# A change to a kernel

A Trainium2 kernel in raw Bass. Each change is traced through the code before it is run; then its result is given, and at the end why.

## The kernel

This version passes the check below. Parts that the changes do not touch are left out, as marked.

~~~python
from contextlib import ExitStack
import concourse.bass as bass
from concourse import mybir
ALU = mybir.AluOpType
ACT = mybir.ActivationFunctionType
AX = mybir.AxisListType
F32 = mybir.dt.float32
F32R = mybir.dt.float32r
I32 = mybir.dt.int32
P = 128
LN_EPS = 1e-5
RATE_EPS = 1e-4
# ... lines 13 to 17 left out
G4 = 4
LEAD = 12
AHEAD = 8
BACKS = 4
NUMBERS = 8
DEEP = 4
PTS = 8
class Region:
    def __init__(self, nc, start):
        self.nc, self.at = nc, start
    def place(self, name, shape, dtype=F32):
        size = 4
        for n in shape[1:]:
            size *= n
        start = (self.at + 31) // 32 * 32
        self.at = start + size
        assert self.at <= self.nc.sbuf_usable_end, (name, self.at)
        return self.nc.alloc_sbuf_tensor_at(name, shape, dtype, offset=start)
def timetable(B, TB, tiles_of, groups):
# ... lines 37 to 52 left out
    early = [("h2_stats", 0), ("h2_norm", 0), ("h2_turn", 0), ("rope", 0, 0, 0), ("rope", 0, 0, 1), ("hi", 0, 0), ("stack", 0, 0),
             ("rope", 0, 1, 0), ("rope", 0, 1, 1), ("hi", 0, 1), ("stack", 0, 1), ("v_mm", 0)]
    for wave in range(B + len(second) - 1):
        for k in reversed(range(len(second))):
            if 0 <= wave - k < B:
                plan.append((second[k], wave - k))
        if wave >= len(second):
            plan += early[:2]
            del early[:2]
    plan += early
    plan.append(("mid", 0))
    side = {}
    def at(tick, *stage):
        side.setdefault(max(tick, -LEAD), []).append(stage)
    units = B * G4
    for n in range(units):
        at(8 * n + 9 - LEAD, "turn_max", n)
        at(8 * n + 9 - LEAD, "send_max", n)
        for kt in range(TB):
            at(8 * n + 2 * kt + 3, "pv", n, kt)
# ... lines 73 to 102 stand in the diff
        if 0 <= tick < 32 * B:
            plan += [("score", 2 * tick), ("score", 2 * tick + 1)]
        plan += side.pop(tick, [])
    rest = [stage for tick in sorted(side) for stage in side[tick]]
    plan.append(("late", 0))
    nt = sum(tiles_of)
    sides = rest + [("sort", 1, k) for k in range(8)] + [("scatter", 1, t) for t in range(groups[1][0] * TB, groups[1][1] * TB)] + [("shift", b) for b in range(B)]
    back = [("gather", groups[0][0])]
    for b in range(*groups[0]):
        if b + 1 < groups[0][1]:
            back.append(("gather", b + 1))
        back += [("combine", b, 0), ("combine", b, 1), ("combine", b, 2), ("combine", b, 3)]
    for j in range(nt + AHEAD + 2):
        for lead, name in ((0, "load"), (AHEAD - 2, "turn"), (AHEAD - 1, "up"), (AHEAD, "hidden"), (AHEAD + 1, "down")):
            if 0 <= j - lead < nt:
                plan.append((name, j - lead))
# ... lines 119 to 125 left out
    for b in range(*groups[1]):
        plan += [("gather", b)]
    for b in range(*groups[1]):
        plan += [("combine", b, k) for k in range(4)]
    return plan
def adaln_block(nc, a, out):
    B, L, D = a["x"].shape
    TB = L // P
    NT = B * TB
    H = 16
    HD = D // H
    E, _, FF = a["W1"].shape
    NF = FF // P
    SCORE_SCALE = float(HD) ** -0.5
    GROUPS = ((0, B - 2), (B - 2, B))
    assert D == P and L == BANK and H == G4 * G4 and 3 * HD < 32
    tiles_of = [(K * L * (hi - lo) + E * (P - 1)) // P for lo, hi in GROUPS]
    order = [(n, j) for n, t in enumerate(tiles_of) for j in range(t)]
    x_tiles = a["x"].rearrange("b (i p) d -> b p i d", p=P)
    out_tiles = out.rearrange("b (i p) d -> b p i d", p=P)
    sorted_x = [nc.dram_tensor(f"sorted_x{n}", [t * P, D], F32).ap() for n, t in enumerate(tiles_of)]
    sorted_y = [nc.dram_tensor(f"sorted_y{n}", [t * P, D], F32).ap() for n, t in enumerate(tiles_of)]
    plan = timetable(B, TB, tiles_of, GROUPS)
    late = plan.index(("late", 0))
    mid_at = plan.index(("mid", 0))
    rates_at = plan.index(("rates", 0))
    turns, bank_of, uses, before_of, holder = {}, {}, [0] * 8, {}, {}
    for at, stage in enumerate(plan):
        name = stage[0]
        if at < rates_at:
            rings = {"x_turn": (0, 1, 2), "gate_mm": (3, 4, 5), "rows_mm": (6, 7), "fuse": (6,)}
        elif at < mid_at:
            rings = {"dt_mm": (0, 1), "decay": (2, 3), "y_mm": (4,), "o_mm": (5,)}
# ... lines 159 to 169 stand in the diff
            k = ring[turns.get(key, 0) % len(ring)]
            turns[key] = turns.get(key, 0) + 1
            uses[k] += 1
            bank_of[stage] = (k, uses[k])
            covered = (k, k + 1) if name == "max" else (k,)
            before_of[stage] = sorted({holder[i] for i in covered if i in holder})
            holder.update({i: bank_of[stage] for i in covered})
    nth, seen = {}, {}
    for stage in plan:
        seen[stage[0]] = seen.get(stage[0], 0) + 1
        nth[stage] = seen[stage[0]]
    with ExitStack() as scope:
        signals = {}
        def signal(name):
            if name not in signals:
                signals[name] = scope.enter_context(nc.semaphore(name))
            return signals[name]
        psum = scope.enter_context(nc.psum_tensor("psum", [P, 8, BANK], F32))
        written = [signal(f"bank{k}_written") for k in range(8)]
        read = [signal(f"bank{k}_read") for k in range(8)]
        def bank(*stage):
            return psum[:, bank_of[stage][0], :]
        def pair(*stage):
            return psum[:, bank_of[stage][0]:bank_of[stage][0] + 2, :]
        def bank_full(*stage):
            k, n = bank_of[stage]
            return written[k], n
        def bank_read(*stage):
            k, n = bank_of[stage]
            return read[k], n
        keep = Region(nc, nc.sbuf_base)
        X = keep.place("X", [P, NT, D])
        ident = keep.place("ident", [P, P])
        rows = keep.place("rows", [P, B, 4, D])
        SB, CB, GG, GBE = range(4)
        vec_names = ["b_dt", "A_log", "Dskip", "bq", "bq_rot", "bk", "bk_rot", "bv"]
        vecs = keep.place("vecs_sb", [P, len(vec_names)])
        row_names = ["bo", "g1", "be1", "g2", "be2"]
        row_pack = keep.place("row_pack_sb", [P, len(row_names) * D + 2 * E])
        rowc = row_pack[:, 0:len(row_names) * D].rearrange("p (n d) -> p n d", d=D)
        bg_row = row_pack[:, len(row_names) * D:len(row_names) * D + E]
        pri_row = row_pack[:, len(row_names) * D + E:len(row_names) * D + 2 * E]
        W_Q, W_QR, W_K, W_KR, W_V, W_O = range(6)
        widths = [6 * D, L, L, P, E, E * NF]
        consts = keep.place("consts_sb", [P, sum(widths)])
        Wqkv, cos_t, sin_t, before, Wg, b1c = (consts[:, sum(widths[:n]):sum(widths[:n + 1])] for n in range(len(widths)))
        Wqkv = Wqkv.rearrange("p (n d) -> p n d", d=D)
        b1c = b1c.rearrange("p (e f) -> p e f", f=NF)
        modc = keep.place("modc", [P, 2, B])
        negrate = keep.place("negrate", [P, 1])
        half = keep.place("half", [P, TB])
        attn_row = keep.place("attn_row", [P, D])
        ones = keep.place("ones", [P, P])
        tile_no = keep.place("tile_no_sb", [1, max(tiles_of)])
        hot = [keep.place(f"hot{k}", [P, E, NT]) for k in range(K)]
        share = [keep.place(f"share{k}", [P, NT]) for k in range(K)]
        slot_of = [keep.place(f"slot_of{k}", [P, NT], I32) for k in range(K)]
# ... lines 227 to 239 stand in the diff
        Wssm = ssm.place("Wssm", [P, 6, D])
        W_INU, W_GATE, W_STATE, W_DT, W_C, W_OUT = range(6)
        Wfused = ssm.place("Wfused", [P, 2, D])
        Wout_b = ssm.place("Wout_b", [P, B, D])
        rate3 = ssm.place("rate3", [P, 3])
        setup = Region(nc, ssm.at)
        dts = [ssm.place(f"dt_{i}", [P, L]) for i in range(DEEP)]
        eds = [ssm.place(f"ed_{i}", [P, L]) for i in range(DEEP)]
        first_pack = setup.place("first_pack_sb", [P, B + 6 * D])
        cT, wmod = first_pack[:, 0:B], first_pack[:, B:B + 6 * D].rearrange("c (n d) -> c n d", n=6)
        silu_c = setup.place("silu_c", [P, B])
        silu_cb = setup.place("silu_cb", [P, B, P])
        bv_b = setup.place("bv_b", [P, P])
        gates = setup.place("gates", [P, 2, B, D])
        gsign = setup.place("gsign", [P, 2, B, D])
        stats_a = setup.place("stats_a", [P, DEEP, TB, 6])
        mv_a = setup.place("mv_a", [P, DEEP, TB, 2])
        rstd_a = setup.place("rstd_a", [P, DEEP, TB])
        xn_a = setup.place("xn_a", [P, DEEP, TB, D])
        early_at = ssm.at
        early = Region(nc, early_at)
        vaug0 = early.place("vaug0", [P, TB, H, 32])
        h2T = early.place("h2T", [P, L])
        rope = [early.place(f"rope{i}", [P, L]) for i in range(2)]
        hi_of = [early.place(f"hi{n}", [P, L], F32R) for n in range(2)]
        lo_of = [early.place(f"lo{n}", [P, L], F32R) for n in range(2)]
        stats_b = early.place("stats_b", [P, 2, TB, 6])
        mv_b = early.place("mv_b", [P, 2, TB, 2])
        rstd_b = early.place("rstd_b", [P, 2, TB])
        constrow = early.place("constrow", [G4 * TB, 2, P])
        mid = Region(nc, rest_at)
        VW = 32
        vaug = [vaug0, mid.place("vaug1", [P, TB, H, VW])]
        PT = [mid.place(f"PT{i}", [P, L]) for i in range(PTS)]
        turned_x = mid.place("turned_x", [P, L])
        negmax = mid.place("negmax", [P, 2, G4 * TB])
        maxT = mid.place("maxT", [G4 * TB, 2, P], F32R)
        oT = mid.place("oT", [P, L])
        rsum = mid.place("rsum", [P, TB, G4])
        ao = mid.place("ao", [P, 2, TB, D])
        lg = mid.place("lg", [P, TB, E])
        t8 = mid.place("t8", [P, 2, TB, E])
        t1 = mid.place("t1", [P, 6, TB])
        NTG = max(h - l for l, h in GROUPS) * TB
        counts = mid.place("counts", [P, E * NTG])
        running = mid.place("running", [P, E * NTG])
        ranks = mid.place("ranks", [P, E * NTG])
        e8 = mid.place("e8", [P, 5, E])
        e8i = mid.place("e8i", [P, E], I32)
        picks = mid.place("picks", [P, NTG])
# ... lines 290 to 301 stand in the diff
        stats_c = end.place("stats_c", [P, 2, TB, 6])
        mv_c = end.place("mv_c", [P, 2, TB, 2])
        rstd_c = end.place("rstd_c", [P, 2, TB])
        assert end.at <= rest_at
        HI1, HI2, LO, MAXROW = 0, HD, 2 * HD, 3 * HD
        col = lambda name: vecs[:, vec_names.index(name):vec_names.index(name) + 1]
        row = lambda name: rowc[:, row_names.index(name), :]
        over_tiles = lambda ap: ap.unsqueeze(1).to_broadcast([P, TB, D])
        over_rows = lambda ap: ap.unsqueeze(1).to_broadcast([P, B, D])
        tiles = lambda t, b: t[:, b * TB:(b + 1) * TB, :]
        flat = lambda ap: ap.rearrange("p i d -> p (i d)")
        unit = lambda n: (n // G4, n % G4)
        def done(*stage):
            return nth[stage]
        def stacked(b, n):
            return 16 * 3 * G4 * (b // 2 + 1)
# ... lines 318 to 321 left out
        def stores_through(n):
            last = sum(tiles_of[:n + 1]) - 1
            return [stores_of(j) for j in range(last - 3, last + 1)]
# ... lines 325 to 328 left out
        def values(n, kt):
            return bank_full("pv", n, 0) if kt == TB - 1 else (signal("values_added"), (TB - 1) * n + kt + 1)
        scatters = [16 * K * TB * (hi - lo) for lo, hi in GROUPS]
        last_unit = B * G4 - 1
        def expert_number(numbers, engine, at):
            n, j = order[at]
            j0, nj = j // NUMBERS * NUMBERS, tiles_of[n]
            if (n, j0) not in numbers:
                _, numbers[n, j0] = nc.values_load_multi_w_load_instructions(
                    expert_of[n][0:1, j0:min(nj, j0 + NUMBERS)], engines=[engine], min_val=0, max_val=E - 1,
                    skip_runtime_bounds_check_because="the sort counts at most E ends and caps the number at E - 1")
            return numbers[n, j0][j - j0]
        def sync_program(sp):
            sp.dma_start(first_pack[:, :], a["first_pack"]).then_inc(signal("first_in"), 16)
            sp.dma_start(tiles(X, 0), x_tiles[0]).then_inc(signal("x_in_0"), 16)
            sp.dma_start(Wssm[:, :, :], a["ssm_pack"].rearrange("c (n d) -> c n d", d=D)).then_inc(signal("ssm_in"), 16)
            sp.dma_start(vecs[:, :], a["vecs"]).then_inc(signal("ssm_in"), 16)
            sp.dma_start(row_pack[:, :], a["row_pack"].partition_broadcast(P)).then_inc(signal("ssm_in"), 16)
            for b in range(1, B):
# ... lines 348 to 356 stand in the diff
                    sp.dma_start(KS[i][r:r + 1, :, :].bitcast(F32), constrow[:, 1, :]).then_inc(signal(f"ones_row_in_{i}"), 16)
            def rates(_):
                sp.wait_ge(signal("const_rows_set"), 1)
# ... lines 360 to 365 stand in the diff
                into = signal(f"{'qk'[n]}_stack_in_{s}")
                if b >= 2:
                    sp.wait_ge(*bank_full("score", 64 * (b - 1) - 1))
                hi, lo = hi_of[n], lo_of[n]
                rows_of = ((HI1, hi), (HI2, hi), (LO, lo)) if n == 0 else ((HI1, hi), (LO, hi), (HI2, lo))
                sp.wait_ge(signal("lo_made"), done("hi", b, n))
# ... lines 372 to 393 stand in the diff
                    sp.wait_ge(*bank_full("turn", j - AHEAD))
                sp.dma_start(xs[j % AHEAD][:, :], sorted_x[n][at * P:(at + 1) * P, :]).then_inc(loads_of(j)[0], 16)
            def down(j):
                n, at = order[j]
                sp.wait_ge(*bank_read("down", j))
                sp.dma_start(sorted_y[n][at * P:(at + 1) * P, :], ys[j % 4][:, :]).then_inc(stores_of(j)[0], 16)
            def combine(b, k):
                if k == 3:
                    sp.wait_ge(signal("out_made"), b + 1)
                    sp.dma_start(out_tiles[b], fin[:, b % 2]).then_inc(outs_of(b)[0], 16)
            part = {"rates": rates, "mid": mid, "stack": stack, "send_max": send_max, "moe_in": moe_in, "load": load, "down": down, "combine": combine}
            for name, *at in plan:
                if name in part:
                    part[name](*at)
            for b in range(B - 2, B):
                sp.wait_ge(*outs_of(b))
        def tensor_program(pe):
            numbers = {}
            def free(*stage):
                for k, n in before_of[stage]:
                    pe.wait_ge(read[k], n)
            def turn_tiles(src, *stage):
                for i in range(TB):
                    last = pe.transpose(bank(*stage)[:, i * P:(i + 1) * P], src(i), ident[:, :])
                last.then_inc(written[bank_of[stage][0]], 1)
            def per_tile(lhsT, rhs, *stage, width=D):
                for i in range(TB):
                    last = pe.matmul(bank(*stage)[:, i * width:(i + 1) * width], lhsT(i), rhs, start=True, stop=True)
                last.then_inc(written[bank_of[stage][0]], 1)
            pe.wait_ge(signal("silu_c_made"), 1)
            for n in range(2):
                last = pe.matmul(psum[:, 0, n * B:(n + 1) * B], wmod[:, n, :], silu_c[:, :], start=True, stop=True)
            last.then_inc(signal("mods_made"), 1)
# ... lines 427 to 444 left out
            def fuse(_):
                free("fuse", 0)
                for n, wi in enumerate((W_STATE, W_DT)):
                    last = pe.matmul(bank("fuse", 0)[:, n * D:(n + 1) * D], Wssm[:, W_INU, :], Wssm[:, wi, :], start=True, stop=True)
                last.then_inc(bank_full("fuse", 0)[0], 1)
# ... lines 450 to 470 left out
            def h2_turn(b):
                free("h2_turn", b)
                pe.wait_ge(signal("h2_made"), done("h2_norm", b))
                turn_tiles(lambda i: tiles(X1, b)[:, i, :], "h2_turn", b)
            def rope_mm(b, n, j):
                free("rope", b, n, j)
                if n == 0 and j == 0:
                    pe.wait_ge(*bank_read("h2_turn", b))
                pe.matmul(bank("rope", b, n, j), Wqkv[:, 2 * n + j, :], h2T[:, :], start=True, stop=True).then_inc(bank_full("rope", b, n, j)[0], 1)
            def v_mm(b):
                free("v_mm", b)
                per_tile(lambda i: h2T[:, i * P:(i + 1) * P], Wqkv[:, W_V, :], "v_mm", b)
            def maxima(t):
                n, q, h = t // 8, t % 8 // 2, t % 2
                b, G = unit(n)
                free("max", t)
                if t % 32 == 0:
                    pe.wait_ge(signal(f"q_stack_in_{b % 2}"), stacked(b, 0))
# ... lines 489 to 495 stand in the diff
                pe.wait_ge(*bank_read("max", 8 * n + 7))
                pe.transpose(bank("turn_max", n)[0:G4 * TB, 0:P], negmax[:, n % 2, :], ident[:, :]).then_inc(bank_full("turn_max", n)[0], 1)
            def score(t):
                n, kt, g = t // 16, t % 16 // G4, t % G4
                b, G = unit(n)
                free("score", t)
                if t % 16 == 0:
# ... lines 503 to 511 stand in the diff
                    free("pv", n, 0)
                    pe.wait_ge(*bank_read("v_mm", b))
                for g in range(G4):
                    t = 16 * n + G4 * kt + g
                    pe.wait_ge(*bank_read("score", t))
                    last = pe.matmul(bank("pv", n, 0)[32 * g:32 * g + 32, :], vaug[b % 2][:, kt, g * G4 + G, :], PT[t % PTS][:, :],
                                     start=kt == 0, stop=kt == TB - 1)
                last.then_inc(values(n, kt)[0], 1)
            def collect(n):
                free("collect", n)
                pe.wait_ge(*bank_read("pv", n, 0))
                turn_tiles(lambda i: oT[:, i * P:(i + 1) * P], "collect", n)
            def ao_turn(b):
                free("ao_turn", b)
                pe.wait_ge(*bank_read("collect", 4 * b + 3))
                turn_tiles(lambda i: ao[:, b % 2, i, :], "ao_turn", b)
            def ao_mm(b):
                free("ao_mm", b)
                pe.wait_ge(*bank_read("ao_turn", b))
                per_tile(lambda i: turned_x[:, i * P:(i + 1) * P], Wqkv[:, W_O, :], "ao_mm", b)
            def x1_turn(b):
                free("x1_turn", b)
                pe.wait_ge(signal("x1_made"), b + 1)
                turn_tiles(lambda i: X1[:, b * TB + i, :], "x1_turn", b)
            def g_mm(b):
                free("g_mm", b)
                pe.wait_ge(*bank_read("x1_turn", b))
                per_tile(lambda i: turned_x[:, i * P:(i + 1) * P], Wg[:, :], "g_mm", b, width=E)
            def sort(n, k):
                if k == 0:
                    nt = (GROUPS[n][1] - GROUPS[n][0]) * TB
                    free("sort", n, 0)
                    pe.wait_ge(signal("experts_summed"), n + 1)
                    flat_r = running[:, 0:E * nt]
                    pe.matmul(bank("sort", n, 0)[:, 0:E * nt], before[:, :], flat_r, start=True, stop=True)
                    pe.matmul(bank("sort", n, 0)[:, E * nt:2 * E * nt], ones[:, :], flat_r, start=True, stop=True).then_inc(bank_full("sort", n, 0)[0], 1)
# ... lines 548 to 551 left out
            def up(j):
# ... lines 553 to 560 left out
                pe.matmul(bank("up", j), xsT[j % 2][:, :], W1[:, bass.ds(e, 1), :].rearrange("p o f -> p (o f)"),
# ... lines 562 to 566 left out
            def down(j):
# ... lines 568 to 570 left out
                for f in range(NF):
                    last = pe.matmul(bank("down", j)[:, 0:D], act_h[j % 2][:, f, :], W2[:, bass.ds(e, 1), f, :].rearrange("p o d -> p (o d)"),
                                     start=f == 0, stop=f == NF - 1)
                last.then_inc(bank_full("down", j)[0], 1)
            part = {"x_turn": x_turn, "gate_mm": gate_mm, "rows_mm": rows_mm, "fuse": fuse, "rates": rates, "dt_mm": dt_mm, "decay": decay,
                    "y_mm": y_mm, "o_mm": o_mm, "h2_turn": h2_turn, "rope": rope_mm, "v_mm": v_mm, "max": maxima, "turn_max": turn_max,
                    "score": score, "pv": pv, "collect": collect, "ao_turn": ao_turn, "ao_mm": ao_mm, "x1_turn": x1_turn, "g_mm": g_mm,
                    "sort": sort, "turn": turn, "up": up, "hidden": hidden, "down": down}
# ... lines 579 to 581 left out
        def scalar_program(act):
# ... lines 583 to 618 left out
            def h2_turn(b):
                act.wait_ge(*bank_full("h2_turn", b))
                if b:
                    act.wait_ge(*bank_full("v_mm", b - 1))
                act.activation(h2T[:, :], bank("h2_turn", b), ACT.Copy).then_inc(bank_read("h2_turn", b)[0], 1)
            def v_mm(b):
                act.wait_ge(*bank_full("v_mm", b))
                if b < 2:
                    act.wait_ge(signal("v_ones_set"), 2 * b + 2)
                else:
                    act.wait_ge(*values(4 * (b - 1) - 1, TB - 1))
                act.activation(vaug[b % 2][:, :, :, 0:HD], bank("v_mm", b).rearrange("p (i h d) -> p i h d", i=TB, h=H), ACT.Copy).then_inc(bank_read("v_mm", b)[0], 1)
            def mid(_):
                act.wait_ge(*bank_read("o_mm", B - 1))
            def score(t):
                act.wait_ge(*bank_full("score", t))
                if t >= PTS:
                    act.wait_ge(*values((t - PTS) // 16, (t - PTS) % 16 // G4))
                act.activation(PT[t % PTS][:, :], bank("score", t), ACT.Exp, scale=SCORE_SCALE).then_inc(bank_read("score", t)[0], 1)
            def pv(n, kt):
                if kt == TB - 1:
                    act.wait_ge(*values(n, kt))
                    if n:
                        act.wait_ge(*bank_full("collect", n - 1))
                    act.activation(oT[:, :], bank("pv", n, 0), ACT.Copy).then_inc(bank_read("pv", n, 0)[0], 1)
            def ao_turn(b):
                act.wait_ge(*bank_full("ao_turn", b))
                if b:
                    act.wait_ge(*bank_full("g_mm", b - 1))
                act.activation(turned_x[:, :], bank("ao_turn", b), ACT.Copy).then_inc(bank_read("ao_turn", b)[0], 1)
            def x1_turn(b):
                act.wait_ge(*bank_full("x1_turn", b))
                act.wait_ge(*bank_full("ao_mm", b))
                act.activation(turned_x[:, :], bank("x1_turn", b), ACT.Copy).then_inc(bank_read("x1_turn", b)[0], 1)
            def route(b, k):
# ... lines 654 to 656 left out
            def hidden(j):
# ... lines 658 to 664 left out
                for f in range(NF):
                    last = act.activation(act_h[j % 2][:, f, :], bank("hidden", j)[:, f * P:(f + 1) * P], ACT.Gelu,
                                          bias=b1c[:, bass.ds(e, 1), f:f + 1].rearrange("p o f -> p (o f)"))
                last.then_inc(bank_read("hidden", j)[0], 1)
            part = {"x_turn": x_turn, "gate_mm": gate_mm, "rows_mm": rows_mm, "rates": rates, "dt_soft": dt_soft, "decay": decay, "h2_turn": h2_turn,
                    "mid": mid, "v_mm": v_mm, "score": score, "pv": pv, "ao_turn": ao_turn, "x1_turn": x1_turn, "route": route, "hidden": hidden}
# ... lines 671 to 673 left out
        def vector_program(dve):
# ... lines 675 to 681 left out
            def statistics(src, stats, mv, into):
                for i in range(TB):
                    last = dve.bn_stats(stats[:, i, :], src[:, i, :])
                then(last)
                held()
                for i in range(TB):
                    last = dve.bn_aggr(mv[:, i, :], stats[:, i, :])
                last.then_inc(into, 1)
            def normed(dst, src, mv, rstd, into):
                for i in range(TB):
                    last = dve.tensor_scalar(dst[:, i, :], src[:, i, :], mv[:, i, 0:1], rstd[:, i:i + 1], ALU.subtract, ALU.mult)
                last.then_inc(into, 1)
# ... lines 694 to 708 left out
            def spread(_):
                dve.wait_ge(signal("silu_c_made"), 1)
                dve.wait_ge(signal("ones_set"), 1)
                for b in range(B):
                    last = dve.tensor_scalar(silu_cb[:, b, :], ones[:, :], silu_c[:, b:b + 1], None, ALU.mult)
                last.then_inc(signal("silu_spread"), 1)
# ... lines 715 to 769 left out
            def h2_stats(b):
                dve.wait_ge(*bank_read("o_mm", b))
                statistics(tiles(X, b), stats_b[:, 0], mv_b[:, 0], signal("h2_summed"))
            def h2_norm(b):
                dve.wait_ge(signal("h2_rstd_made"), done("h2_norm", b))
                normed(tiles(X1, b), tiles(X, b), mv_b[:, 0], rstd_b[:, 0], signal("h2_normed"))
            def rope_half(b, n, j):
                dve.wait_ge(*bank_full("rope", b, n, j))
                if j == 0 and (b or n):
                    dve.wait_ge(signal("lo_made"), done("hi", b, n) - 1)
                bias = (("bq", "bq_rot"), ("bk", "bk_rot"))[n][j]
                dve.scalar_tensor_tensor(out=rope[j][:, :], in0=bank("rope", b, n, j), scalar=col(bias), in1=(cos_t, sin_t)[j][:, :],
                                         op0=ALU.add, op1=ALU.mult).then_inc(bank_read("rope", b, n, j)[0], 1)
            def hi(b, n):
                dve.wait_ge(signal("rope_added"), done("hi", b, n))
                if b:
                    dve.wait_ge(signal(f"{'qk'[n]}_stack_in_{(b - 1) % 2}"), stacked(b - 1, n))
                dve.tensor_copy(hi_of[n][:, :], rope[0][:, :]).then_inc(signal("hi_made"), 1)
            def mid(_):
                dve.wait_ge(*bank_read("o_mm", B - 1))
            def maxima(t):
                n, q, h = t // 8, t % 8 // 2, t % 2
                dve.wait_ge(*bank_full("max", t))
                if t % 8 == 0 and n >= 2:
                    dve.wait_ge(*bank_full("turn_max", n - 2))
                into = negmax[:, n % 2, :].rearrange("p (g q) -> p g q", g=G4)[:, 2 * h:2 * h + 2, q]
                dve.tensor_reduce(into, pair("max", t), AX.X, ALU.max, negate=True).then_inc(bank_read("max", t)[0], 1)
            def turn_max(n):
                dve.wait_ge(*bank_full("turn_max", n))
                if n >= 2:
                    dve.wait_ge(signal(f"max_in_{(n - 2) % 4}"), 16 * G4 * ((n - 2) // 4 + 1))
                dve.tensor_copy(maxT[:, n % 2, :], bank("turn_max", n)[0:G4 * TB, 0:P]).then_inc(bank_read("turn_max", n)[0], 1)
            def collect(n):
                b, G = unit(n)
                o = bank("collect", n).rearrange("p (i j r) -> p i j r", i=TB, j=G4)
                dve.wait_ge(*bank_full("collect", n))
                if G == 0 and b >= 2:
                    dve.wait_ge(*bank_full("ao_turn", b - 2))
                if n:
                    dve.wait_ge(*bank_read("collect", n - 1))
                then(dve.reciprocal(rsum[:, :, :].unsqueeze(3), o[:, :, :, HD:HD + 1]))
                held()
                dst = ao[:, b % 2, :, :].rearrange("p i (j r d) -> p i j r d", j=G4, r=G4)[:, :, :, G, :]
                dve.tensor_tensor(dst, o[:, :, :, 0:HD], rsum[:, :, :].unsqueeze(3).to_broadcast([P, TB, G4, HD]), ALU.mult).then_inc(bank_read("collect", n)[0], 1)
            def ao_mm(b):
                hs = tiles(X1, b)
                dve.wait_ge(*bank_full("ao_mm", b))
                dve.wait_ge(signal("attn_row_added"), b + 1)
                dve.tensor_tensor(flat(hs), flat(hs), bank("ao_mm", b), ALU.add).then_inc(bank_read("ao_mm", b)[0], 1)
            def x1_stats(b):
                dve.wait_ge(*bank_read("ao_mm", b))
                statistics(tiles(X1, b), stats_b[:, 1], mv_b[:, 1], signal("x1_summed"))
            def x1_norm(b):
                dve.wait_ge(signal("x1_rstd_made"), b + 1)
                normed(tiles(X1, b), tiles(X1, b), mv_b[:, 1], rstd_b[:, 1], signal("x1_normed"))
            def route(b, k):
# ... lines 826 to 831 left out
                if k == 0:
                    dve.wait_ge(*bank_full("g_mm", b))
                    dve.tensor_tensor(lg[:, :, :], bank("g_mm", b)[:, 0:TB * E].rearrange("p (i e) -> p i e", e=E), erow(bg_row[:, :]), ALU.add).then_inc(bank_read("g_mm", b)[0], 1)
                elif k == 1:
                    dve.wait_ge(*bank_read("g_mm", b))
# ... lines 837 to 877 left out
            def sort(n, k):
# ... lines 879 to 883 left out
                last = run[:, :, nt - 1]
# ... lines 885 to 887 left out
                elif k == 1:
                    dve.wait_ge(*bank_full("sort", n, 0))
                    dve.tensor_copy(flat_c, bank("sort", n, 0)[:, E * nt:2 * E * nt])
                    dve.tensor_copy(ranks[:, 0:E * nt], bank("sort", n, 0)[:, 0:E * nt]).then_inc(bank_read("sort", n, 0)[0], 1)
                    dve.wait_ge(*bank_read("sort", n, 0))
                    then(dve.tensor_tensor_scan(flat_r, ones[:, 0:1].to_broadcast([P, E * nt]), flat_c, 0.0, ALU.mult, ALU.add))
                elif k == 2:
                    held()
                    dve.tensor_copy(n_of[:, 0:1], last[:, 0:1])
                    then(dve.tensor_tensor(n_of[:, 1:E], last[:, 1:E], last[:, 0:E - 1], ALU.subtract))
# ... lines 898 to 910 left out
                elif k == 4:
                    held()
                    then(dve.scalar_tensor_tensor(out=start, in0=tmp, scalar=float(P), in1=last, op0=ALU.mult, op1=ALU.subtract))
# ... lines 914 to 922 left out
                elif k == 6:
                    for c in range(K):
# ... lines 925 to 929 left out
                        last = dve.tensor_copy(slot_of[c][:, t0:t0 + nt], picks[:, 0:nt])
                        if c < K - 1:
                            then(last)
                    last.then_inc(signal("slots_known"), 1)
# ... lines 934 to 954 left out
            def down(j):
# ... lines 956 to 964 left out
                dve.tensor_tensor(ys[j % 4][:, :], bank("down", j)[:, 0:D], b2_rows[:, bass.ds(e, 1), :].rearrange("p o d -> p (o d)"), ALU.add).then_inc(bank_read("down", j)[0], 1)
            def shift(b):
                dve.tensor_tensor(tiles(X, b), tiles(X, b), over_tiles(rows[:, b, GBE, :]), ALU.add).then_inc(signal("residual_shifted"), 1)
            def combine(b, k):
                s, t0 = b % 2, b * TB
                if k == 0:
                    dve.wait_ge(*gathered(b, 0))
                    for i in range(TB):
                        last = dve.scalar_tensor_tensor(out=X1[:, t0 + i, :], in0=back[0][:, b % BACKS, i, :], scalar=share[0][:, t0 + i:t0 + i + 1], in1=X1[:, t0 + i, :],
                                                        op0=ALU.mult, op1=ALU.add)
                    then(last)
                elif k == 1:
                    dve.wait_ge(*gathered(b, 1))
                    held()
                    for i in range(TB):
                        last = dve.scalar_tensor_tensor(out=X1[:, t0 + i, :], in0=back[1][:, b % BACKS, i, :], scalar=share[1][:, t0 + i:t0 + i + 1], in1=X1[:, t0 + i, :],
                                                        op0=ALU.mult, op1=ALU.add)
                    last.then_inc(signal("combined"), 1)
# ... lines 983 to 992 left out
                    held()
                    dve.wait_ge(signal("residual_shifted"), b + 1)
                    dve.tensor_tensor(fin[:, s], fin[:, s], tiles(X, b), ALU.add).then_inc(signal("out_made"), 1)
            part = {"x_stats": x_stats, "x_norm": x_norm, "spread": spread, "gates": gate_rows, "fuse": fuse, "rates": rates, "dt_mm": dt_mm,
                    "decay": decay, "scan": scan, "y_mm": y_mm, "skip": skip, "o_mm": o_mm, "h2_stats": h2_stats, "h2_norm": h2_norm,
                    "rope": rope_half, "hi": hi, "mid": mid, "max": maxima, "turn_max": turn_max, "collect": collect, "ao_mm": ao_mm,
                    "x1_stats": x1_stats, "x1_norm": x1_norm, "route": route, "sort": sort, "turn": turn, "up": up, "down": down,
                    "shift": shift, "combine": combine}
            for name, *at in plan:
                if name in part:
                    part[name](*at)
        def gpsimd_program(pool):
            def inverse_root(mv, rstd, made, n):
                pool.tensor_scalar(rstd[:, :], mv[:, :, 1], LN_EPS, None, ALU.add).then_inc(signal("guard_added"), 1)
                guards[0] += 1
# ... lines 1008 to 1016 stand in the diff
                    pool.wait_ge(signal("half_set"), 1)
                pool.wait_ge(signal("x_summed"), b + 1)
                inverse_root(mv_a[:, s], rstd_a[:, s], signal("x_rstd_made"), b)
            def gate_rows(_):
                pool.wait_ge(*bank_read("rows_mm", B - 1))
                pool.tensor_scalar(rows[:, :, CB, :], rows[:, :, CB, :], 1.0, 1.0, ALU.add, ALU.mult)
                pool.wait_ge(signal("gates_made"), 1)
                pool.wait_ge(signal("ssm_in"), 48)
                pool.tensor_tensor(rows[:, :, GG, :], gates[:, 1, :, :], over_rows(row("g2")), ALU.mult).then_inc(signal("gate_rows_made"), 1)
                pool.tensor_tensor(rows[:, :, GBE, :], gates[:, 1, :, :], over_rows(row("be2")), ALU.mult).then_inc(signal("gate_rows_made"), 1)
            def value_ones(i):
                pool.memset(vaug[i][:, :, :, HD:VW], 0.0).then_inc(signal("v_ones_set"), 1)
                pool.wait_ge(signal("v_ones_set"), 2 * i + 1)
                pool.memset(vaug[i][:, :, :, HD:HD + 1], 1.0).then_inc(signal("v_ones_set"), 1)
            def rates(_):
                pool.wait_ge(signal("const_rows_set"), 1)
                value_ones(0)
                pool.wait_ge(signal("rates_made"), 1)
            def dt_soft(b):
# ... lines 1036 to 1041 stand in the diff
            def h2_norm(b):
                hs = tiles(X1, b)
                pool.wait_ge(signal("h2_normed"), done("h2_norm", b))
                pool.tensor_tensor(hs, hs, over_tiles(rows[:, b, CB, :]), ALU.mult).then_inc(signal("h2_scaled"), 1)
                pool.wait_ge(signal("h2_scaled"), done("h2_norm", b))
                pool.tensor_tensor(hs, hs, over_tiles(rows[:, b, SB, :]), ALU.add).then_inc(signal("h2_made"), 1)
            def hi(b, n):
                pool.wait_ge(*bank_read("rope", b, n, 0))
                pool.wait_ge(*bank_read("rope", b, n, 1))
                pool.tensor_tensor(rope[0][:, :], rope[0][:, :], rope[1][:, :], ALU.add).then_inc(signal("rope_added"), 1)
                pool.wait_ge(signal("hi_made"), done("hi", b, n))
                pool.tensor_tensor(lo_of[n][:, :], rope[0][:, :], hi_of[n][:, :].bitcast(F32), ALU.subtract).then_inc(signal("lo_made"), 1)
            def mid(_):
                pool.wait_ge(*bank_read("o_mm", B - 1))
                value_ones(1)
            def ao_turn(b):
                hs = tiles(X1, b)
                pool.wait_ge(*bank_full("h2_turn", b))
                pool.wait_ge(signal("h2_made"), done("h2_norm", b))
# ... lines 1061 to 1063 left out
            def x1_stats(b):
                pool.wait_ge(signal("x1_summed"), b + 1)
                inverse_root(mv_b[:, 1], rstd_b[:, 1], signal("x1_rstd_made"), b)
            def x1_norm(b):
# ... lines 1068 to 1072 left out
            def scatter(n, t):
                if t == GROUPS[n][0] * TB:
                    pool.wait_ge(signal("slots_known"), n + 1)
                    pool.wait_ge(signal("x1_made"), GROUPS[n][1])
                    if n == 0:
                        pool.wait_ge(signal("zeroed"), 32)
                for c in range(K):
                    pool.indirect_dma_start(sorted_x[n], bass.IndirectOffsetOnAxis(ap=slot_of[c][:, t:t + 1], axis=0),
# ... lines 1081 to 1096 left out
            part = {"x_stats": x_stats, "gates": gate_rows, "rates": rates, "dt_soft": dt_soft, "h2_stats": h2_stats, "h2_norm": h2_norm, "hi": hi,
                    "mid": mid, "ao_turn": ao_turn, "x1_stats": x1_stats, "x1_norm": x1_norm, "scatter": scatter, "gather": gather, "combine": combine}
# ... lines 1099 to 1117 left out
def _layout(inputs):
    import numpy as np
    g = {k: np.asarray(v) for k, v in inputs.items()}
    B, L, D = g["L0_attn_x"].shape
    E, _, FF = g["L0_ffn_W1"].shape
    H, HD = 16, D // 16
    order = np.array([(4 * gg + G) * HD + d for gg in range(4) for d in range(HD) for G in range(4)])
    swap = np.array([(c // HD) * HD + (c % HD + HD // 2) % HD for c in range(D)])
    rot = swap[order]
    d_of = order % HD
    inv = 1.0 / 10000.0 ** (np.arange(0, HD, 2, dtype=np.float32) / np.float32(HD))
    freqs = (np.arange(L, dtype=np.float32)[:, None] * inv.astype(np.float32)[None, :]).astype(np.float32)
    emb = np.concatenate([freqs, freqs], -1)
    cos, sin = np.cos(emb).astype(np.float32), np.sin(emb).astype(np.float32)
    sign = np.where(d_of < HD // 2, -1.0, 1.0).astype(np.float32)
# ... lines 1133 to 1136 left out
    return {
        "x": c(g["L0_attn_x"]), "first_pack": f32(g["L0_c"].T, g["L0_wmod"]), "ident": np.eye(D, dtype=np.float32),
        "ssm_pack": f32(Wi[:D], Wi[D:].T, g["L0_attn_W_state"].T, g["L0_attn_W_dt"].T, g["L0_attn_W_C"].T, g["L0_attn_W_out"].T),
        "vecs": c(np.stack([g["L0_attn_b_dt"], g["L0_attn_A_log"], g["L0_attn_D"], g["L0_ffn_bq"][order], g["L0_ffn_bq"][rot],
# ... lines 1141 to 1143 left out
        "consts": f32(g["L0_ffn_Wq"][:, order], g["L0_ffn_Wq"][:, rot], g["L0_ffn_Wk"][:, order], g["L0_ffn_Wk"][:, rot],
                      g["L0_ffn_Wv"], g["L0_ffn_Wo"], cos.T[d_of], sin.T[d_of] * sign[:, None],
                      np.triu(np.ones((D, D), np.float32), 1), g["L0_ffn_Wg"],
                      flat(g["L0_ffn_b1"].reshape(E, FF // D, D).transpose(2, 0, 1))),
        "tile_no": np.arange(2 * B * L // D + E, dtype=np.float32)[None],
        "W1": c(g["L0_ffn_W1"]), "W2": c(g["L0_ffn_W2"]), "b2": c(g["L0_ffn_b2"]),
# ... lines 1150 to 1161 left out
~~~

## The check

Each version is built for the chip and then run in the instruction-level simulator with its race detector on. The run must end, and the outputs must be finite and agree with the reference within bounds. A version can fail by a data race, a semaphore race, a deadlock, NaN or inf, wrong values, a read of memory that it has not written, or a refusal by the build. The simulator fills memory that was never written with NaN and refuses most reads of bytes that still belong to an earlier tile. The race detector takes semaphore waits and drains, with what follows from them, as order. Queue order serves between TensorE's matmuls and transposes, except in the row-tile case below; on another engine it does not order a compute instruction's write after an earlier compute instruction's read, whatever the distance. It also counts as data races, when nothing orders them, two engines on one PSUM bank and 32-partition quadrant, reads included; two matmuls from different row tiles of one tiling mode into one bank and quadrant; and two Pool instructions in which different Q7 cores both read or both write the same 16 partitions, the cores being counted from each operand's start partition. A wait on an engine's compute instruction covers its earlier compute instructions. Most reads of SBUF or PSUM bytes last written under another tensor's name are refused, padding included.

## Change 1, to the kernel above

~~~diff
--- before.py
+++ after.py
@@ -73,30 +73,30 @@
         at(8 * n + 11, "collect", n)
     for b in range(1, B):
         r = 32 * (b - 1)
-        at(r - 14, "h2_stats", b)
-        at(r - 12, "h2_norm", b)
-        at(r - 7, "h2_turn", b)
+        at(r - 24, "h2_stats", b)
+        at(r - 21, "h2_norm", b)
+        at(r - 15, "h2_turn", b)
+        for n, j, tick in ((0, 0, -9), (0, 1, -7), (1, 0, -1), (1, 1, 1)):
+            at(r + tick, "rope", b, n, j)
         for n in range(2):
-            for j in range(2):
-                at(r - 5 + 4 * n + j, "rope", b, n, j)
-            at(r - 2 + 4 * n, "hi", b, n)
-            at(r + 1 + 4 * n, "stack", b, n)
+            at(r - 6 + 8 * n, "hi", b, n)
+            at(r - 4 + 8 * n, "stack", b, n)
         at(r + 4, "v_mm", b)
     for b in range(B):
         r = 32 * b + 32
-        at(r + 5, "ao_turn", b)
-        at(r + 6, "ao_mm", b)
-        at(r + 8, "x1_stats", b)
-        at(r + 9, "x1_norm", b)
-        at(r + 13, "x1_turn", b)
-        at(r + 15, "g_mm", b)
+        at(r + 7, "ao_turn", b)
+        at(r + 9, "ao_mm", b)
+        at(r + 11, "x1_stats", b)
+        at(r + 12, "x1_norm", b)
+        at(r + 15, "x1_turn", b)
+        at(r + 20, "g_mm", b)
         for k in range(22):
-            at(r + 16 + k // 2, "route", b, k)
+            at(r + 20 + k // 2, "route", b, k)
     for k in range(8):
-        at(32 * groups[0][1] + 28 + k // 2, "sort", 0, k)
+        at(32 * groups[0][1] + 32 + k // 2, "sort", 0, k)
     for t in range(groups[0][1] * TB):
-        at(32 * groups[0][1] + 32 + t, "scatter", 0, t)
-    at(32, "moe_in", 0)
+        at(32 * groups[0][1] + 36 + t, "scatter", 0, t)
+    at(32 * (B - 1) + 1, "moe_in", 0)
     for tick in range(-LEAD, 32 * B + 8):
         if tick + LEAD < 32 * B:
             plan.append(("max", tick + LEAD))
@@ -159,11 +159,11 @@
             rings.update({name: (6, 7) for name in ("h2_turn", "rope", "v_mm")})
         else:
             rings = {"max": (0, 2), "score": (4, 5), "turn": (0,), "up": (1, 2), "hidden": (3, 4), "down": (5,)}
-            rings.update({name: (7,) for name in ("h2_turn", "rope", "v_mm", "turn_max", "collect", "ao_turn", "ao_mm", "x1_turn", "g_mm")})
+            rings.update({name: (7,) if at < late else (6, 7) for name in ("h2_turn", "rope", "v_mm", "turn_max", "collect", "ao_turn", "ao_mm", "x1_turn", "g_mm")})
             if stage[0] == "pv":
                 rings["pv"] = (6,) if stage[2] == 0 else ()
             if stage[0] == "sort":
-                rings["sort"] = (7,) if stage[2] == 0 else ()
+                rings["sort"] = rings["collect"] if stage[2] == 0 else ()
         ring = rings.get(name)
         if ring:
             key = ring if at < late else (ring, "late")
@@ -227,13 +227,14 @@
         expert_of = [keep.place(f"expert_of{n}", [1, t], I32) for n, t in enumerate(tiles_of)]
         hT = Region(nc, keep.at).place("hT", [P, B, L])
         X1 = keep.place("X1", [P, NT, D])
-        W1 = keep.place("W1_sb", [P, E, FF])
-        W2 = keep.place("W2_sb", [P, E, NF, D])
-        b2_rows = keep.place("b2_rows", [P, E, D])
-        zeros = Region(nc, keep.at - 4 * E * (2 * FF + D)).place("zeros", [P, E * FF * 2])
+        b2_at = keep.at
+        QS, KS = [None, None], [None, None]
+        KS[0] = keep.place("KS0", [P, G4, L], F32R)
+        experts_at = keep.at
+        QS[0] = keep.place("QS0", [P, H, L], F32R)
         late_at = keep.at
-        KS = [keep.place(f"KS{i}", [P, G4, L], F32R) for i in range(2)]
-        QS = [keep.place(f"QS{i}", [P, G4, L], F32R) for i in range(2)]
+        KS[1] = keep.place("KS1", [P, G4, L], F32R)
+        QS[1] = keep.place("QS1", [P, H, L], F32R)
         rest_at = keep.at
         ssm = Region(nc, rest_at)
         gate = ssm.place("gate", [P, B, L])
@@ -290,12 +291,14 @@
         compared = mid.place("compared", [1, max(tiles_of), E])
         tile_expert = mid.place("tile_expert", [1, max(tiles_of)])
         assert mid.at <= early_at
-        end = Region(nc, max(early.at, setup.at))
+        W1 = Region(nc, experts_at).place("W1_sb", [P, E, FF])
+        W2 = Region(nc, experts_at + 4 * E * FF).place("W2_sb", [P, E, NF, D])
+        b2_rows = Region(nc, b2_at).place("b2_rows", [P, E, D])
+        end = Region(nc, late_at)
         xs = [end.place(f"xs{i}", [P, D]) for i in range(AHEAD)]
         xsT = [end.place(f"xsT{i}", [P, P]) for i in range(2)]
         raw = [end.place(f"raw{i}", [P, FF]) for i in range(2)]
         act_h = [end.place(f"act_h{i}", [P, NF, P]) for i in range(2)]
-        end = Region(nc, late_at)
         ys = [end.place(f"ys{i}", [P, D]) for i in range(4)]
         back = [end.place(f"back{k}", [P, BACKS, TB, D]) for k in range(K)]
         fin = end.place("fin", [P, 2, TB, D])
@@ -348,9 +351,10 @@
                 sp.dma_start(tiles(X, b), x_tiles[b]).then_inc(signal(f"x_in_{b}"), 16)
             sp.dma_start(consts[:, :], a["consts"]).then_inc(signal("consts_in"), 16)
             sp.dma_start(tile_no[:, :], a["tile_no"][:, 0:max(tiles_of)]).then_inc(signal("consts_in"), 16)
-            sp.wait_ge(signal("zeros_set"), 4)
+            sp.wait_ge(signal("cleared_0"), 5)
             for n, t in enumerate(tiles_of):
-                sp.dma_start(sorted_x[n].rearrange("(p r) d -> p (r d)", p=P), zeros[:, 0:t * D]).then_inc(signal("zeroed"), 16)
+                sp.dma_start(sorted_x[n].rearrange("(p r) d -> p (r d)", p=P),
+                             QS[0][:, :, :].bitcast(F32).rearrange("p h t -> p (h t)")[:, 0:t * D]).then_inc(signal("zeroed"), 16)
             def set_ones(i):
                 for g in range(G4):
                     r = 32 * g + MAXROW
@@ -360,6 +364,7 @@
                 set_ones(0)
                 sp.wait_ge(signal("zeroed"), 32)
             def mid(_):
+                sp.wait_ge(signal("cleared_1"), 5)
                 set_ones(1)
             def stack(b, n):
                 s = b % 2
@@ -372,22 +377,24 @@
                 for g in range(G4):
                     for r, part in rows_of:
                         r0 = 32 * g + r
-                        dst = (QS, KS)[n][s][r0:r0 + HD, :, :]
+                        dst = QS[s][r0:r0 + HD, g * G4:(g + 1) * G4, :] if n == 0 else KS[s][r0:r0 + HD, :, :]
                         sp.dma_start(dst.bitcast(F32), part[32 * g:32 * g + 32, :].bitcast(F32)).then_inc(into, 16)
             def send_max(n):
                 b, G = unit(n)
                 sp.wait_ge(*bank_read("turn_max", n))
                 for g in range(G4):
                     r = 32 * g + MAXROW
-                    sp.dma_start(QS[b % 2][r:r + 1, G, :].bitcast(F32), maxT[g * TB:(g + 1) * TB, n % 2, :].bitcast(F32)).then_inc(signal(f"max_in_{n % 4}"), 16)
+                    sp.dma_start(QS[b % 2][r:r + 1, g * G4 + G, :].bitcast(F32), maxT[g * TB:(g + 1) * TB, n % 2, :].bitcast(F32)).then_inc(signal(f"max_in_{n % 4}"), 16)
             def moe_in(_):
-                sp.wait_ge(signal("zeroed"), 32)
+                sp.wait_ge(*bank_full("score", 64 * (B - 1) - 1))
                 for e in range(E):
                     sp.dma_start(W1[:, e, :], a["W1"][e]).then_inc(signal("moe_weights_in"), 16)
                     sp.dma_start(W2[:, e, :, :], a["W2"][e].rearrange("(f p) d -> p f d", p=P)).then_inc(signal("moe_weights_in"), 16)
                 sp.dma_start(b2_rows[:, :, :], a["b2"].partition_broadcast(P)).then_inc(signal("moe_weights_in"), 16)
             def load(j):
                 n, at = order[j]
+                if j == 0:
+                    sp.wait_ge(*values(last_unit, TB - 1))
                 if at == 0:
                     sp.wait_ge(signal(f"scattered_{n}"), scatters[n])
                 if j >= AHEAD:
@@ -489,7 +496,7 @@
                     pe.wait_ge(signal(f"k_stack_in_{b % 2}"), stacked(b, 1))
                 for j in range(2):
                     r = 32 * (2 * h + j)
-                    last = pe.matmul(pair("max", t)[:, j, :], QS[b % 2][r:r + MAXROW, G, q * P:(q + 1) * P], KS[b % 2][r:r + MAXROW, G, :], start=True, stop=True)
+                    last = pe.matmul(pair("max", t)[:, j, :], QS[b % 2][r:r + MAXROW, (2 * h + j) * G4 + G, q * P:(q + 1) * P], KS[b % 2][r:r + MAXROW, G, :], start=True, stop=True)
                 last.then_inc(bank_full("max", t)[0], 1)
             def turn_max(n):
                 free("turn_max", n)
@@ -503,9 +510,7 @@
                     pe.wait_ge(signal(f"max_in_{n % 4}"), 16 * G4 * (n // 4 + 1))
                 if t % 64 == 0:
                     pe.wait_ge(signal(f"ones_row_in_{b % 2}"), 16 * G4)
-                r = 32 * g
-                pe.matmul(bank("score", t), KS[b % 2][r:r + MAXROW + 1, G, kt * P:(kt + 1) * P], QS[b % 2][r:r + MAXROW + 1, G, :],
-                          start=True, stop=True).then_inc(bank_full("score", t)[0], 1)
+                pe.matmul(bank("score", t), KS[b % 2][:, G, kt * P:(kt + 1) * P], QS[b % 2][:, g * G4 + G, :], start=True, stop=True).then_inc(bank_full("score", t)[0], 1)
             def pv(n, kt):
                 b, G = unit(n)
                 if kt == 0:
@@ -1008,9 +1013,11 @@
                 pool.wait_ge(signal("guard_added"), guards[0])
                 pool.tensor_tensor(rstd[:, :], rstd[:, :], half[:, :], ALU.pow).then_inc(made, 1)
             guards = [0]
-            for piece in range(4):
-                width = 2 * E * FF // 4
-                pool.memset(zeros[:, piece * width:(piece + 1) * width], 0.0).then_inc(signal("zeros_set"), 1)
+            def clear(i, piece):
+                at = KS[i][:, :, :] if piece == 0 else QS[i][:, 4 * piece - 4:4 * piece, :]
+                pool.memset(at.bitcast(F32), 0.0).then_inc(signal(f"cleared_{i}"), 1)
+            for piece in range(5):
+                clear(0, piece)
             def x_stats(b):
                 s = b % DEEP
                 if b == 0:
@@ -1036,6 +1043,8 @@
                 s = b % DEEP
                 pool.wait_ge(signal("dt_made"), b + 1)
                 pool.tensor_scalar(eds[s][:, :], dts[s][:, :], DT_MAX, negrate[:, 0:1], ALU.min, ALU.mult).then_inc(signal("dt_scaled"), 1)
+                if b < 5:
+                    clear(1, b)
             def h2_stats(b):
                 pool.wait_ge(signal("h2_summed"), done("h2_stats", b))
                 inverse_root(mv_b[:, 0], rstd_b[:, 0], signal("h2_rstd_made"), b)
~~~

### Trace

1. Hunks in order.
- Timetable: h2, rope, hi and stack stages of batch b move earlier; ao, x1, route, sort and scatter move later; `moe_in` goes from tick 32 to 32(B-1)+1.
- Rings: small stages after `late` alternate banks 6 and 7; `sort` follows.
- Placement: QS becomes `[P, H, L]` twice. W1, W2 and b2_rows lie over QS[0] and KS[0]; `zeros` is gone.
- `end` now starts wholly at `late_at`, over KS[1] and QS[1].
- Sync: waits `cleared_0`, `cleared_1`; zeroes sorted_x from QS[0]; new stack and send_max indices; `moe_in` waits a score; `load(0)` waits the last pv.
- Tensor: max reads head (2h+j)*4+G; score contracts all 128 partitions.
- Pool: `clear(0, 0..4)` at the start, `clear(1, b)` in `dt_soft` for b<5.

2. Sizes. L=512, D=128, TB=4, H=16, HD=8. B, E and FF are not printed; B=8, E=8, FF=512 fit the names and code and are taken as an assumption. KS is 8 KiB and QS 32 KiB each, so the block is 80 KiB. Before it held W1 16, W2 16, b2 4, KS 16, QS 16 = 68 KiB. Growth is 12 KiB. The old `end` at `max(early.at, setup.at)` held xs 4096, xsT 1024, raw 4096, act_h 4096 = 13312 bytes above the peak. That tail is gone, and 12288 < 13312, so the new peak is 1024 bytes below one that built.

3. Does each overlay fit? W1+W2 = 32 KiB, exactly QS[0]. b2_rows 4 KiB lies in KS[0]. `end`: 13312 + ys 2048 + back 16384 + fin 4096 + statistics 288 = 36128 bytes, against 40960 to `rest_at`. The assert holds. Zero source: t = (1024*6+8*127)//128 = 55, 55*128 = 7040 columns out of 8192. hT, 16 KiB, still covers exactly X1.

4. Does the full-height score add foreign terms or read unwritten bytes? `clear` piece 0 covers KS[i] on all partitions; pieces 1..4 cover heads 0..15 of QS[i]. Stack writes QS rows 32g+0..23 only in heads 4g..4g+3, and send_max writes row 32g+24 only in head 4g+G. For g=1, G=2 the operand is head 6, nonzero only in rows 32..56; KS rows of other groups, their ones rows included, meet exact zeros. Rows 25..31 are zero on both sides. Later batches rewrite the same rows, so the zeros survive. The name stays QS/KS, and values agree with the old 25-row product.

5. Who orders the clears? Set 0: sync does `wait_ge(cleared_0, 5)` before the zero DMAs and before `set_ones(0)`; then `wait_ge(zeroed, 32)` in `rates` comes before any stack. So the DMA reads of QS[0] end before stack(0,0) writes it. Set 1: dt_soft 0..4 raise `cleared_1` to 5, and sync's `mid` waits 5 before `set_ones(1)`; stack(1,0) is after mid. Tensor reads follow the stack semaphores, which inherit both. No other tensor sits in KS[1]/QS[1] before `late`: ssm, setup, early and mid begin at or above `rest_at`. Five clears need B of at least 5.

6. Can send_max now race with a score reading all partitions? Score of unit n reads heads g*4+G for its own G. The next unit's send_max writes heads with G+1, disjoint columns. G wraps only into the other set. Max matmuls read 24 rows, without row 24. Score's wait on `max_in_` covers its own head. The matmul pair of a max still targets two banks.

7. Sync head-of-line: stack(b,0) sits at r-4 and waits `score 64(b-1)-1`, planned at tick r-1. Does anything up to that score need a later sync stage? Its last unit is 4(b-1)-1, whose send_max is at 8n-3 = r-11, ahead of the stack. The next send_max is r-3, needed by tick r. Vector hi(b,1) at r+2 needs only batch b-1's stacks. For b=2, r=32: stack at 28, score 63 at tick 31, send_max(3) at 21. No cycle. Max for batch b starts at r+20, after stack(b,1) at r+4.

8. Moved h2 chain. b=1: stats, norm and turn all clamp to tick -12 and keep insertion order; ropes at -9, -7, hi -6, ropes -1, 1, hi 2, v_mm 4. h2T: scalar waits `bank_full("v_mm", b-1)`, tick r-28, before r-15. rope[0] is protected by `lo_made` done-1. mv_b of batch b+1 at r+8 comes after rope(b,1,1) at r+1, whose full bank follows h2_normed of b, so the vector read of mv_b is ordered. vaug: v_mm(b) at r+4 waits the pv at r+1, earlier in the plan.

9. Moved x1 chain. collect(4b+3) is at r+3, ao_turn r+7, ao_mm +9, stats +11, norm +12, turn +15, g_mm +20, and route 0 also +20 but inserted after g_mm. ao_turn's wait on g_mm(b-1) is at r-12. Batch 5's last route is 222, sort 0 starts at 224, slots at k=6 is 227, scatter 228. Batch 6's routes start at 244. All waits point backwards in the plan.

10. After `late`. Batch 7's ao_mm (265) joins the rest list: 27 stages instead of 26. The interleave in lines 119 to 125 is left out; one more entry in about 51 against some 78 rounds is small. Banks: ao_mm takes 6, x1_turn 7, g_mm 6, sort 7. `holder` still names pv(31,0) for bank 6, and `before_of` makes the tensor engine wait its read. `rings["collect"]` exists in that branch. Turn, up, hidden and down use 0..5, disjoint from them.

11. `moe_in` at tick 225 waits score 447, the last of batch 6, planned at 223. Batch 7 uses set 1. That score followed every stack, ones row, send_max and max read of set 0, so all are ordered before the weight DMAs, the removed `zeroed` wait included (step 5). W1 is written whole under its own name before `up`.

12. `load(0)` waits `values(31, 3)`, the last pv. Pv waits score reads, so every read of KS[1]/QS[1] is finished. xsT, raw, act_h and ys derive from loaded tiles; back and fin derive from stores and gathers. pv(31,3) is at tick 257, before the loads, so sync does not hang.

13. Legality: Pool memset of fp32 through bitcast in SBUF is allowed. Whether the builder objects to zeros written as fp32 and read as float32r the Trainium skill does not say; ones rows already arrive through an F32 bitcast. Matmul of K=128, M=128, N=512 fills one bank.

14. Weighing: no fault found. The riskiest access is the weight DMA over QS[0]/KS[0], closed by `sp.wait_ge(*bank_full("score", 64 * (B - 1) - 1))`; next the xs load over KS[1], closed by the last pv wait. Remaining doubt lies in assumed sizes, the hidden interleave and the float32r zeros. The forecast is a pass.

Verdict before the run: it passes the check (chance of passing: 85 in 100).

### Result

The version passed the check.

## Why change 1 passed

A near version read memory that it had not written, or went out of bounds:

~~~text
RuntimeError: Attempt to read data for sbuf tensor KS0_71 (id: 28) accessed memory that's partially uninitialized
~~~

From that version to this one:

~~~diff
--- before.py
+++ after.py
@@ -352,5 +352,5 @@
             sp.dma_start(consts[:, :], a["consts"]).then_inc(signal("consts_in"), 16)
             sp.dma_start(tile_no[:, :], a["tile_no"][:, 0:max(tiles_of)]).then_inc(signal("consts_in"), 16)
-            sp.wait_ge(signal("cleared_0"), 4)
+            sp.wait_ge(signal("cleared_0"), 5)
             for n, t in enumerate(tiles_of):
                 sp.dma_start(sorted_x[n].rearrange("(p r) d -> p (r d)", p=P),
@@ -365,5 +365,5 @@
                 sp.wait_ge(signal("zeroed"), 32)
             def mid(_):
-                sp.wait_ge(signal("cleared_1"), 4)
+                sp.wait_ge(signal("cleared_1"), 5)
                 set_ones(1)
             def stack(b, n):
@@ -1015,6 +1015,7 @@
             guards = [0]
             def clear(i, piece):
-                pool.memset(QS[i][:, 4 * piece:4 * piece + 4, :].bitcast(F32), 0.0).then_inc(signal(f"cleared_{i}"), 1)
-            for piece in range(4):
+                at = KS[i][:, :, :] if piece == 0 else QS[i][:, 4 * piece - 4:4 * piece, :]
+                pool.memset(at.bitcast(F32), 0.0).then_inc(signal(f"cleared_{i}"), 1)
+            for piece in range(5):
                 clear(0, piece)
             def x_stats(b):
@@ -1043,5 +1044,5 @@
                 pool.wait_ge(signal("dt_made"), b + 1)
                 pool.tensor_scalar(eds[s][:, :], dts[s][:, :], DT_MAX, negrate[:, 0:1], ALU.min, ALU.mult).then_inc(signal("dt_scaled"), 1)
-                if b < 4:
+                if b < 5:
                     clear(1, b)
             def h2_stats(b):
~~~

The weakest point is the score matmul. It used to read 25 rows of one group; now it reads `KS[b % 2][:, G, kt * P:(kt + 1) * P]` and `QS[b % 2][:, g * G4 + G, :]` on all 128 partitions. In KS, the stack DMAs fill rows 32g to 32g+23 and `set_ones` fills row 32g+24. Rows 32g+25 to 32g+31 have no writer except piece 0 of `clear`, `KS[i][:, :, :] if piece == 0`.

The near version cleared only QS, in four pieces, and waited for 4. Its message names `KS0_71` as "partially uninitialized"; the reader is likely the score matmul, the one printed read that spans those rows. Zeros in QS do not excuse it: the simulator refuses unwritten bytes, and an unwritten NaN times zero is NaN.

With the fifth piece, `sp.wait_ge(signal("cleared_0"), 5)` stands ahead of the zeroing DMAs and the ones rows on the sync queue. In `mid`, the wait for `cleared_1` to reach 5 stands ahead of the second set's ones rows, fed by `if b < 5`. The stacks and ones rows follow those waits, and the tensor engine waits for them. QS must be zero for correct values, since it cancels the other groups' KS rows; KS only has to be written and finite. That the read needs written bytes is the check's rule, shown by the message; the rows come from the code.

On a chip. No chip run of this version is shown, and a pass in the simulator leaves that open.

The trace in hindsight. The forecast was right. Step 4 decided it: it took both operands over all partitions and credited piece 0 with covering KS; step 5 ordered the clears.

Step 1 is false in saying that all the rope, hi and stack stages of a batch move earlier: `rope(b, 1, 0)` stays at r-1 and `hi(b, 1)` at r+2, while `rope(b, 1, 1)` moves later, from r to r+1. Step 8 uses the right ticks.

Step 10 is false in "some 78 rounds": the tile counts are 55 and 23, 78 together, but `for j in range(nt + AHEAD + 2)` runs 88 rounds. Its 51 side entries recount correctly as 27 + 8 + 8 + 8.

Step 2 guessed B, E and FF, on which the sizes in steps 2 and 3 and ticks in steps 9 to 12 rest. Step 10 also leans on the left-out interleave. The pass settles the space, the deadlock doubt and the simulator's acceptance of zeros written as F32 and read as F32R.

To carry over. When a matmul is widened from a few partitions to all 128 and zeros in one operand are meant to cancel the extra rows, check that every row of both operands has a writer ordered before the first read, padding rows included.
